# A change to a kernel

A Trainium2 kernel in raw Bass. Each change is traced through the code before it is run; then its result is given, and at the end why.

## The inputs

The reference program's inputs, by name, type and shape:

~~~text
L0_attn_a_hidden_states: float32 [8, 1024, 128]
L0_attn_a_conv_w: float32 [128, 4]
L0_attn_a_Wq: float32 [128, 64]
L0_attn_a_Wk: float32 [128, 64]
L0_attn_a_Wv: float32 [128, 128]
L0_attn_a_Wb: float32 [128, 4]
L0_attn_a_Wg: float32 [128, 128]
L0_attn_a_norm_w: float32 [32]
L0_attn_a_Wo: float32 [128, 128]
L0_attn_b_W_rkv: float32 [128, 384]
L0_attn_b_b_rkv: float32 [384]
L0_attn_b_W_o: float32 [128, 128]
L0_attn_b_b_o: float32 [128]
L0_attn_b_nu_log: float32 [128]
L0_attn_b_gamma_log: float32 [128]
L0_ffn_router_w: float32 [8, 128]
L0_ffn_w_fc: float32 [8, 128, 512]
L0_ffn_b_fc: float32 [8, 512]
L0_ffn_w_proj: float32 [8, 512, 128]
L0_ffn_b_proj: float32 [8, 128]
~~~

## The kernel

This version passes the check below. Parts that the changes do not touch are left out, as marked.

~~~python
from contextlib import ExitStack
import concourse.bass as bass
from concourse import mybir
F32 = mybir.dt.float32
F32R = mybir.dt.float32r
U32 = mybir.dt.uint32
ALU = mybir.AluOpType
ACT = mybir.ActivationFunctionType
AXX = mybir.AxisListType.X
P = 128
D = 128
HEADS = 4
DK = 16
DKP = 32
DV = 32
RH = DV + DK
C = 32
# ... lines 18 to 23 left out
def bc(ap, axis, n):
    v = ap.unsqueeze(axis)
    shape = list(v.shape)
    shape[axis] = n
    return v.to_broadcast(shape)
class Chain:
    def __init__(self, eng, sem):
        self.eng, self.sem, self.base, self.k = eng, sem, 0, 0
    def mark(self, ins):
        ins.then_inc(self.sem, 1)
        self.k += 1
        return self.k
    def link(self, ins):
        self.mark(ins)
        self.wait()
    def wait(self, k=None):
        self.eng.wait_ge(self.sem, self.base + (self.k if k is None else k))
    def enter(self, i, per):
        self.done, self.per, self.k = self.base + self.k, per, 0
        self.base = i * per + self.done
    def leave(self, n):
        assert self.k == self.per, f"{self.k} links in the body, {self.per} stated"
        self.base, self.k = self.done + n * self.per, 0
def hybrid_kernel(nc, ap, out, phases=4):
    assert phases == 4
    B, L, _ = ap["hidden"].shape
    NB = B * L // P
    BPB = L // P
    E, _, HID = ap["w_fc"].shape
    HC = HID // P
    GB = 4
    GT = GB * P
    HB = GB // 2
    HT = HB * P
    N_HALVES = (2 * B * L - E) // HT + E
    N_FULL = (N_HALVES - E) // 2
# ... lines 60 to 65 stand in the diff
    ROW = D + 2 * E
    TO = D + E
    IR = 8
    OR = 4
    WB = 4 * HID + 2 * E
    BF, BP, OH = 4 * HID, 4 * HID + HC, 4 * HID + E
    XB = 4
    GPB = BPB // GB
    assert GPB == 2 and B == 2 * Q and L == B * P
    CG = BPB // 2
    NCK = L // C
# ... lines 77 to 80 left out
    with ctx:
        delta_ctx = ExitStack()
        def sb(name, shape, dt=F32):
            return ctx.enter_context(nc.sbuf_tensor(name, [P] + shape, dt))
# ... lines 85 to 96 left out
        iota8 = sb("iota8", [E])
        ids = sb("ids", [NB])
        first = sb("first", [E])
        restart = sb("restart", [E, BPB])
        steps = sb("steps", [NST])
        tiles = sb("tiles", [NT])
        filler = sb("filler", [ROW])
        ones_row = sb("ones_row", [P])
# ... lines 105 to 118 left out
        before = sb("before", [P])
# ... lines 120 to 143 left out
        run = sb("run", [2, E, BPB])
# ... lines 145 to 147 left out
        slot_u = sb("slot_u", [2, 2, BPB], U32)
# ... lines 149 to 184 left out
        oT = sb1("oT", [GT])
        def flat(v):
            return v.rearrange("p s t -> p (s t)")
        def diagonal_blocks(t, i, what):
            start, dims = {
                "ml": (0, [[C, i], [1, i]]),
                "row": (C * i, [[1, i]]),
                "row out": (i, [[C, i]]),
            }[what]
            return bass.AP(tensor=t[:, :, :].tensor, offset=t[:, :, :].offset + start,
                           ap=[list(t[:, :, :].ap[0]), [SUB * C + SUB, 2]] + dims)
        delta_ctx.close()
        n_e = sb("n_e", [E])
        over = sb("over", [E, NST])
        pairs = sb("pairs", [E])
        took_to = sb("took_to", [E])
        took = sb("took", [E])
        halves = sb("halves", [E])
# ... lines 203 to 208 stand in the diff
        row0 = sb("row0", [E])
        in_e = sb("in_e", [NT, E])
        in_f = sb("in_f", [NT, E])
        tab = sb("tab", [2, NT])
        tab_u = sb("tab_u", [2, NT], U32)
        end_u = sb("end_u", [E], U32)
        hidf = sb("hidf", [2, HC, GT])
        lin_ctx = ExitStack()
        lin = lin_ctx.enter_context(nc.sbuf_tensor("lin", [P, 4, L], F32))
        l_yT, l_r0, l_r1, l_x = (lin[:, k, :] for k in range(4))
# ... lines 219 to 222 left out
        rs1 = lin_ctx.enter_context(nc.sbuf_tensor("rs1", [P, 2 * L], F32))
        l_oT = lin_ctx.enter_context(nc.sbuf_tensor("l_oT", [P, 2, GT], F32))
        lin_ctx.close()
        fin_ctx = ExitStack()
        fin = fin_ctx.enter_context(nc.sbuf_tensor("fin", [P, B - 1, 2 * L], F32))
        fin_ctx.close()
        wb = sb("wb", [XB, WB], F32R)
        xt = sb("xt", [XB, GB, ROW])
        yTh = sb("yTh", [2, GT], F32R)
        yTl = sb("yTl", [2, GT], F32R)
        hidh = sb("hidh", [2, HC, GT], F32R)
        hidl = sb("hidl", [2, HC, GT], F32R)
        out_t = sb("out_t", [2, GT])
# ... lines 236 to 238 left out
        idt = sb("idt", [IR, GB], U32)
# ... lines 240 to 250 left out
        xs = nc.dram_tensor("xs", [SPARE + GT, ROW], F32, kind="Internal").ap()
        res = [nc.dram_tensor(f"res{m}", [2 * B * L, D], F32, kind="Internal").ap() for m in range(2)]
        SEMS = {}
        def s(name):
            if name not in SEMS:
                SEMS[name] = sem(name)
            return SEMS[name]
# ... lines 258 to 291 left out
        R_VAR = 10
# ... lines 293 to 301 left out
        R_SEND = (25, 23, 32, 33)
        SLOTS = 42
        BK_O, BK_P, BK_B, BK_A = 4, 5, 6, 7
        def route_banks(g):
            return (BK_P,) * 4 if g < B else (0, 0, 1, 1)
        WS0, QS0, KV0 = 0, 2 * DV, 0
# ... lines 308 to 313 stand in the diff
        N_PREP = 2 * E
# ... lines 315 to 321 stand in the diff
            if k in short_at:
                column.append(N_FULL + short_at[k])
            else:
                column.append(fulls)
                fulls += 1
        def blocks_of(t):
            return GB if column[t % NT] < N_FULL else HB
        def puts(t, p):
            return sum(blocks_of(k) for k in range(t) if k % OR == p)
        def prep_in(sp, k):
            e, kind = divmod(k, 2)
            if k >= 1:
                sp.wait_ge(s("p_lo"), k)
            src = ap["w_proj"][e].rearrange("(c p) n -> p c n", p=P) if kind else ap["w_fc"][e]
            dst = raw[:, :].rearrange("p (c n) -> p c n", c=HC) if kind else raw[:, :]
            sp.dma_start(dst, src).then_inc(s("p_in"), 16)
        @block.sync
        def _(sp):
            def load_groups(k):
                g0, g1 = LOADS[k]
                for r in range(2):
                    for j in range(Q):
                        src = ap["hidden"][Q * r + j, g0 * P:g1 * P, :].rearrange("(c t) d -> t c d", t=C)
                        sp.dma_start(x_rows(j, g0, g1, r), src).then_inc(s(f"x_in{k}"), 16)
# ... lines 346 to 355 left out
            with nc.allow_non_contiguous_dma(reason="a few hundred 4-byte elements, once"):
                for dst, src in loads:
                    sp.dma_start(dst, src).then_inc(s("w_in"), 16)
            for k in range(1, len(LOADS)):
                sp.wait_ge(s(f"x_in{k - 1}"), 16 * B)
                load_groups(k)
            prep_in(sp, 0)
            for k in range(N_PREP):
                e, kind = divmod(k, 2)
                sp.wait_ge(s("p_lo"), k + 1)
                sp.dma_start(wblob[e, :, kind * 2 * HID:(kind + 1) * 2 * HID],
                             hl[:, :, :].rearrange("p z f -> p (z f)").bitcast(F32)).then_inc(s("p_out"), 16)
                if k + 1 < N_PREP:
                    prep_in(sp, k + 1)
            sp.wait_ge(s("setup_sb"), 1)
            with nc.allow_non_contiguous_dma(reason="64 bytes a partition and expert, once"):
                sp.dma_start(wblob.rearrange("e p w -> p e w")[:, :, 4 * HID:WB], cst[:, :, :]).then_inc(s("p_cst"), 16)
            sp.wait_ge(s("fillers"), 1)
            sp.dma_start(xs[SPARE:SPARE + GT, :].rearrange("(p j) c -> p j c", j=GB), bc(filler[:, :], 1, GB)).then_inc(s("spare"), 16)
# ... lines 375 to 408 stand in the diff
                    sp.dma_start(xt[:, b, 0:nb], xs[bass.ds(row, nb * P), :].rearrange("(p j) c -> p j c", j=nb))\
                        .then_inc(sm(f"x{b}"), 16)
                    if t >= t0 + ahead:
                        weights(t)
            def results_sync(m):
                for p in range(OR):
                    sp.wait_ge(s(f"moe_put{p}"), 16 * puts((m + 1) * NT, p))
                for b in range(m * B, (m + 1) * B):
                    at, landed, _ = results_at(b)
                    if 2 <= b < B:
                        sp.wait_ge(s("r_took"), b - 1)
                    for k in range(2):
                        by_row = res[m][k * B * L:(k + 1) * B * L, :].rearrange("(p n) c -> p n c", p=P)
                        sp.dma_start(rs[at][:, k], by_row[:, b % B * BPB:(b % B + 1) * BPB, :]).then_inc(s(landed), 16)
# ... lines 423 to 426 left out
            sp.wait_ge(s("stored"), 16 * B * (B // 2))
        @block.gpsimd
        def _(pool):
# ... lines 430 to 433 left out
            pool.memset(ones_row[:, :], 1.0)
# ... lines 435 to 437 left out
            pool.affine_select(out=ident[:, :], in_=ident[:, :], compare_op=ALU.not_equal, fill=1.0,
                               base=0, pattern=[[-1, P]], channel_multiplier=1)
            t_diag = t_p[:, :, :]
            pool.affine_select(out=t_diag, in_=t_diag, compare_op=ALU.not_equal, fill=1.0,
                               base=0, pattern=[[1, C], [-1, C]], channel_multiplier=0)
            pool.iota(iota8[:, :], pattern=[[1, E]], base=0, channel_multiplier=0,
                      allow_small_or_imprecise_dtypes=True)
            pool.iota(first[:, :], pattern=[[CAP, E]], base=0, channel_multiplier=0,
                      allow_small_or_imprecise_dtypes=True)
            pool.iota(steps[:, :], pattern=[[HT, NST]], base=0, channel_multiplier=0,
                      allow_small_or_imprecise_dtypes=True)
            pool.iota(tiles[:, 0:N_FULL], pattern=[[1, N_FULL]], base=0, channel_multiplier=0,
                      allow_small_or_imprecise_dtypes=True)
            pool.iota(tiles[:, N_FULL:NT], pattern=[[1, N_SHORT]], base=0, channel_multiplier=0,
                      allow_small_or_imprecise_dtypes=True)
            pool.iota(ids[:, :], pattern=[[1, NB]], base=0, channel_multiplier=NB, allow_small_or_imprecise_dtypes=True)
# ... lines 454 to 456 left out
            ch.link(pool.memset(filler[:, :], 0.0))
            pool.affine_select(out=before[:, :], in_=before[:, :], compare_op=ALU.is_ge, fill=0.0,
                               base=-1, pattern=[[1, P]], channel_multiplier=-1)
            pool.memset(restart[:, :, 0:1], 0.0)
            pool.iota(filler[:, TO:TO + E], pattern=[[0, E]], base=2 * B * L, channel_multiplier=0,
                      allow_small_or_imprecise_dtypes=True)
            ch.link(pool.affine_select(out=cst[:, :, E:2 * E], in_=cst[:, :, E:2 * E], compare_op=ALU.not_equal, fill=1.0,
                                       base=0, pattern=[[1, E], [-1, E]], channel_multiplier=0))
            ch.eng.sem_inc(s("fillers"), 1)
            for q in range(Q):
                r = slice(C * q, C * q + C)
                ins = pool.affine_select(out=m_p[r, :], in_=m_p[r, :], compare_op=ALU.is_ge, fill=0.0,
                                         base=0, pattern=[[1, C]], channel_multiplier=-1)
# ... lines 470 to 523 left out
            def moe_pool(m):
                def sm(name):
                    return s(f"moe_{name}")
                for t in range(m * NT, (m + 1) * NT):
                    pool.wait_ge(sm("row"), t + 1)
                    for j in range(blocks_of(t)):
                        pool.indirect_dma_start(
                            res[m][:, :], bass.IndirectOffsetOnAxis(idt[:, t % IR, j:j + 1], 0),
                            orow[:, t % OR, j, :], None, bounds_check=2 * B * L - 1, oob_is_err=False).then_inc(sm(f"put{t % OR}"), 16)
# ... lines 533 to 549 left out
        def _(ve):
# ... lines 551 to 553 left out
            def variances(n0, nb, var_sem, y_sem, y_at, stats=stats, mv=mv, rstd=rstd, shift=shift):
# ... lines 555 to 563 left out
                ve.tensor_scalar(rstd[:, 0:nb], mv[:, 0:nb, 1], LN_EPS, None, ALU.add).then_inc(s(var_sem), 1)
# ... lines 565 to 574 left out
            def stage_a(g, t):
# ... lines 576 to 584 left out
                for k, (dst, c0, h0) in enumerate(((kn[:, g % 3], 0, 0), (qn[:, :, :], KW, HEADS))):
                    if t == A_KN + k:
                        ve.wait_ge(s("d_rn"), g + 1)
                        ve.tensor_tensor(dst.rearrange("p n (h d) -> p n h d", d=DK),
                                         kqv[:, :, c0:c0 + KW].rearrange("p n (h d) -> p n h d", d=DK),
                                         bc(rn[:, :, h0:h0 + HEADS], 3, DK), ALU.mult).then_inc(s("d_kn"), 1)
# ... lines 591 to 602 left out
                if t == A_RK:
                    ve.wait_ge(s("d_kn"), 2 * g + 1)
                    ve.tensor_tensor(R[:, g % 2, :, :, DV:RH], kn[:, g % 3].rearrange("p n (h d) -> p n h d", d=DK),
                                     bc(beta[:, :, :], 3, DK), ALU.mult).then_inc(s("d_R"), 1)
                if t in A_GRAM:
                    c = A_GRAM.index(t)
                    ve.wait_ge(s("d_gram"), g * CG + c + 1)
                    both = slice(2 * c, 2 * c + 2)
# ... lines 611 to 613 left out
                    ve.tensor_tensor(gp[:, g % 3, both].rearrange("p n (a h) t -> p (n a) h t", h=2), grams[:, :, :, 1],
                                     bc(bc(m_p[:, :], 1, 2), 1, 4), ALU.mult).then_inc(s("d_gp"), 1)
            def row_of_inverse(g, t, step):
# ... lines 617 to 620 left out
                if 1 <= i < C and step == 0:
                    if i == 1:
                        ve.wait_ge(s("d_np"), g + 1)
                    else:
                        ch.wait(marks["row"])
# ... lines 626 to 639 left out
            def stage_b(g, t):
                if t == B_TC:
                    ch.wait(marks["row"])
# ... lines 643 to 646 left out
            def stage_c(g, t):
                for c in range(CG):
                    k = t - C_AT[c]
                    at = g * CG + c
                    both = slice(2 * c, 2 * c + 2)
                    def by_pair(v):
                        return v.rearrange("p n (a d) -> p (n a) d", d=2 * DV)
                    if k == C_V:
                        ve.wait_ge(s("d_ws"), at + 1)
                        ve.wait_ge(s("d_uw"), at + 1)
                        ve.tensor_tensor(by_pair(vp[:, at % 2]), by_pair(u[:, g % 2, both]), ps[:, 0:4, WS0:WS0 + 2 * DV],
                                         ALU.subtract).then_inc(s("d_vp"), 1)
                    if k == C_S and at + 1 < NCK:
                        ve.wait_ge(s("d_kv"), at + 1)
                        for h in range(2):
                            cols = slice(DV * h, DV * h + DV)
# ... lines 663 to 671 left out
            def post(g, half, t):
# ... lines 673 to 675 left out
                if t == P_SS[half]:
                    ve.wait_ge(s("d_osq"), g * GPB + half + 1)
                    ch.link(ve.tensor_reduce(ro[:, half], osq[:, :, :].rearrange("p n (h d) -> p (n h) d", d=DV),
                                             AXX, ALU.add))
                    ve.tensor_scalar(ro[:, half], ro[:, half], 1.0 / DV, RMS_EPS, ALU.mult, ALU.add)\
                        .then_inc(s("d_oss"), 1)
                if t == P_GATE[half]:
                    marks["gs"] = ch.mark(ve.tensor_tensor(gs4, gs4, o4, ALU.mult))
                if t == P_O[half]:
                    ch.wait(marks["gs"])
                    ve.wait_ge(s("d_ro"), g * GPB + half + 1)
                    ve.tensor_tensor(o4.rearrange("p n (h d) -> p (n h) d", d=DV),
                                     gs4.rearrange("p n (h d) -> p (n h) d", d=DV),
                                     bc(ro[:, half], 2, DV), ALU.mult).then_inc(s("d_og"), 1)
                if t == P_X[half]:
                    ve.wait_ge(s("d_out"), g * GPB + half + 1)
                    xg = x[:, g * BPB + half * GB:g * BPB + (half + 1) * GB, :]
                    ve.tensor_tensor(xg, xg, ps[:, BK_P, :].rearrange("p (n c) -> p n c", n=GB), ALU.add)\
                        .then_inc(s("d_x"), 1)
            def route_variances(g):
                if g >= B:
                    ve.wait_ge(s("l_x"), (g - B + 2) * GPB)
                variances(g % B * BPB, BPB, "moe_var", "moe_y", g * BPB, r_stats, r_mv, r_rstd, r_shift)
            def choose(g):
# ... lines 700 to 706 left out
                k = ch.mark(ins)
                ve.tensor_tensor(dlt[:, :], top[:, :, 1], top[:, :, 0], ALU.subtract).then_inc(s("moe_dlt"), 1)
                ch.wait(k)
                ch.link(ve.tensor_copy(idxf[:, :, :], idx[:, :, 0:2]))
                for k in range(2):
                    ins = ve.tensor_tensor(oh[:, k], bc(iota8[:, :], 1, BPB), bc(idxf[:, :, k], 2, E), ALU.is_equal)
                ch.link(ins)
                ve.tensor_tensor(hit[:, :, :], oh[:, 0], oh[:, 1], ALU.add).then_inc(s("moe_hit"), 1)
            def weigh(g):
# ... lines 716 to 720 left out
                for k in range(2):
                    ins = ve.tensor_tensor(ohw[:, k], oh[:, k], bc(w12[:, k, :], 2, E), ALU.mult)
                ch.link(ins)
                ch.mark(ve.tensor_tensor(ysc[:, g % 2, :, D:D + E], ohw[:, 0], ohw[:, 1], ALU.add))
                ch.mark(ve.scalar_tensor_tensor(ysc[:, g % 2, :, TO:TO + E], oh[:, 1], float(B * L),
                                                bc(ids[:, g % B * BPB:(g % B + 1) * BPB], 2, E), ALU.mult, ALU.add))
            def place(g):
# ... lines 728 to 730 left out
                base = first[:, :] if g % B == 0 else run[:, 1 - g % 2, :, BPB - 1]
                ch.link(ve.tensor_tensor(tot[:, :, 0], tot[:, :, 0], base, ALU.add))
                ch.link(ve.tensor_tensor_scan(run[:, g % 2].rearrange("p e n -> p (e n)"),
                                              restart[:, :, :].rearrange("p e n -> p (e n)"),
                                              tot[:, :, :].rearrange("p e n -> p (e n)"), 0.0, ALU.mult, ALU.add))
                ch.link(ve.tensor_tensor(pos[:, :, :], run[:, g % 2], total, ALU.subtract))
                ch.link(ve.tensor_tensor(pos[:, :, :], pos[:, :, :],
                                         ps[:, route_banks(g)[3], 0:BPB * E].rearrange("p (n e) -> p e n", n=BPB), ALU.add))
                ch.link(ve.tensor_tensor(at[:, :, :, :], oh[:, :, :, :],
                                         bc(pos[:, :, :].rearrange("p e n -> p n e"), 1, 2), ALU.mult))
                ch.link(ve.tensor_reduce(slot[:, :, :], at[:, :, :, :], AXX, ALU.add))
# ... lines 742 to 751 stand in the diff
                    weigh(g)
                if t == R_PLACE:
                    place(g)
            def prep_low(i, t):
                k = prep_piece(i, t)
                if k is not None:
                    ve.wait_ge(s("p_hi"), k + 1)
                    ve.tensor_tensor(hl[:, 1, :], raw[:, :], hl[:, 0, :].bitcast(F32), ALU.subtract)\
# ... lines 760 to 762 left out
            for h in range(2):
                ch.link(ve.tensor_reduce(mcol[:, h, :], by_head[:, h], AXX, ALU.add))
                ve.tensor_reduce(head_of[:, h, 0:1], mcol[:, h, :], AXX, ALU.add).then_inc(s("masks"), 1)
            ve.memset(S[:, 0], 0.0).then_inc(s("d_S"), 1)
            for i in range(-3, B + 1):
                for t in range(SLOTS):
# ... lines 769 to 778 left out
                        stage_r(i - 1, t)
                    if state:
                        post(i, 0, t)
                    if inverse:
                        stage_b(i + 1, t)
                    if 0 <= i + 2 < B:
# ... lines 785 to 832 stand in the diff
                def tokens_low(t):
                    ve.wait_ge(sm("yh"), t + 1)
                    if t >= 2:
                        ve.wait_ge(sm("fc"), (t - 1) * HC)
                    n = blocks_of(t) * P
                    ve.tensor_tensor(yTl[:, t % 2, 0:n], ps[:, 4, 0:n], yTh[:, t % 2, 0:n].bitcast(F32), ALU.subtract)\
                        .then_inc(sm("yl"), 1)
                def weights(t):
                    b = t % XB
                    ve.wait_ge(sm(f"w{b}"), 16 * (t // XB + 1))
                    ve.wait_ge(sm(f"x{b}"), 16 * (t // XB + 1))
                    if t >= IR:
                        ve.wait_ge(sm(f"put{t % OR}"), 16 * puts(t - IR + 1, t % OR))
                    n = blocks_of(t)
                    own = bc(bc(wb[:, b, OH:OH + E].bitcast(F32), 1, 2), 1, n)
                    ch.link(ve.tensor_tensor(wsel[:, 0:n], xt[:, b, 0:n, D:ROW].rearrange("p j (z e) -> p j z e", z=2),
                                             own, ALU.mult))
                    ch.link(ve.tensor_reduce(wts[:, t % IR, 0:n], wsel[:, 0:n], AXX, ALU.add))
                    ve.tensor_copy(idt[:, t % IR, 0:n], wts[:, t % IR, 0:n, 1]).then_inc(sm("wts"), 1)
                def hidden_low(t, c):
# ... lines 853 to 855 left out
                    n = blocks_of(t) * P
                    if c >= 2:
                        ch.link(ve.tensor_copy(hidh[:, t % 2, c, 0:n], hidf[:, t % 2, c, 0:n]))
                    ve.tensor_tensor(hidl[:, t % 2, c, 0:n], hidf[:, t % 2, c, 0:n], hidh[:, t % 2, c, 0:n].bitcast(F32), ALU.subtract)\
                        .then_inc(sm("lo"), 1)
                def rows(t):
                    ve.wait_ge(sm("oT2"), t + 1)
                    if t >= OR:
                        ve.wait_ge(sm(f"put{t % OR}"), 16 * puts(t - OR + 1, t % OR))
                    n = blocks_of(t)
                    ve.tensor_tensor(orow[:, t % OR, 0:n], ps[:, 6, 0:n * P].rearrange("p (j c) -> p j c", j=n),
                                     bc(wts[:, t % IR, 0:n, 0], 2, D), ALU.mult).then_inc(sm("row"), 1)
                t0, t1 = m * NT, (m + 1) * NT
# ... lines 869 to 874 stand in the diff
                    for c in range(HC):
                        if t < t1:
# ... lines 877 to 885 stand in the diff
                ve.wait_ge(s(landed), count)
                xb = x[:, b % B * BPB:(b % B + 1) * BPB, :]
                ch.link(ve.tensor_tensor(rs[at][:, 0], rs[at][:, 0], rs[at][:, 1], ALU.add))
                ins = ve.tensor_tensor(xb, xb, rs[at][:, 0], ALU.add)
                ins.then_inc(s("r_took"), 1)
                ve.wait_ge(s("r_took"), b + 1)
            def linrec_vector():
                def residual(b):
                    for half in range(GPB):
                        ve.wait_ge(s("l_out"), b * GPB + half + 1)
                        xg = x[:, bass.ds(b * BPB + half * GB, GB), :]
                        ve.tensor_tensor(xg, xg, ps[:, 3 + 3 * half, :].rearrange("p (n c) -> p n c", n=GB), ALU.add)\
                            .then_inc(s("l_x"), 1)
# ... lines 899 to 901 left out
                def scans(b):
                    p = b % 2
                    for half in range(GPB):
                        ve.wait_ge(s("l_k"), b * GPB + half + 1)
                        here = slice(Q * half, Q * half + Q)
# ... lines 907 to 911 left out
                    ch.mark(ve.tensor_tensor_scan(flat(l_u1), flat(l_dec), flat(l_kv), 0.0, ALU.mult, ALU.add))
                    ch.link(ve.tensor_tensor_scan(flat(l_u2), flat(l_dec), flat(l_k[p]), 0.0, ALU.mult, ALU.add))
                def ratio(b):
                    p = b % 2
                    if b + 1 < B:
                        ch.mark(ve.tensor_copy(l_k[1 - p][:, :, 0:1], l_u2[:, :, P:P + 1]))
# ... lines 918 to 920 left out
                    ch.mark(ve.tensor_copy(l_kv[:, :, 0], carry[:, :]))
# ... lines 922 to 927 left out
                    ve.tensor_tensor(l_x.rearrange("p (c q t) -> p c q t", c=CG, t=C),
# ... lines 929 to 937 left out
                for b in range(B + 2):
                    if b >= 2:
                        weigh(B + b - 2)
                        place(B + b - 2)
                    if b + 1 < B:
                        next_rows(b + 1)
# ... lines 944 to 956 stand in the diff
        @block.scalar
        def _(act):
            loads = [
                (b_rkv[:, :], ap["b_rkv"].rearrange("(t p) -> p t", p=P)),
                (nu_col[:, :], ap["nu_log"].rearrange("(p a) -> p a", a=1)),
# ... lines 962 to 994 left out
            def stage_a(g, t):
# ... lines 996 to 1007 left out
                if 0 <= half < GPB:
                    hb = slice(half * GB, (half + 1) * GB)
# ... lines 1010 to 1069 left out
            def route_turned(g):
                for half in range(GPB):
                    act.wait_ge(s("moe_yT"), g * GPB + half + 1)
                    act.copy(yTf[:, half * GT:(half + 1) * GT], ps[:, route_banks(g)[half], :]).then_inc(s("moe_yf"), 1)
# ... lines 1074 to 1083 left out
            def prep_high(i, t):
                k = prep_piece(i, t)
                if k is not None:
                    act.wait_ge(s("p_in"), 16 * (k + 1))
                    if k >= 1:
                        act.wait_ge(s("p_out"), 16 * k)
# ... lines 1090 to 1113 left out
            def moe_scalar(m):
                def sm(name):
                    return s(f"moe_{name}")
                def tokens_high(t):
# ... lines 1118 to 1120 left out
                    n = blocks_of(t) * P
                    act.copy(yTh[:, t % 2, 0:n], ps[:, 4, 0:n]).then_inc(sm("yh"), 1)
                def hidden(t, c):
# ... lines 1124 to 1128 left out
                    b_col = wb[:, t % XB, BF + c:BF + c + 1].bitcast(F32)
                    n = blocks_of(t) * P
# ... lines 1131 to 1134 left out
                def outputs(t):
# ... lines 1136 to 1138 left out
                    n = blocks_of(t) * P
                    act.activation(out_t[:, t % 2, 0:n], ps[:, 5, 0:n], ACT.Identity, bias=wb[:, t % XB, BP:BP + 1].bitcast(F32))\
                        .then_inc(sm("oT"), 1)
                t0, t1 = m * NT, (m + 1) * NT
                tokens_high(t0)
                for t in range(t0, t1 + 1):
                    if t + 1 < t1:
                        tokens_high(t + 1)
                    for c in range(HC):
                        if t < t1:
# ... lines 1149 to 1155 stand in the diff
            with nc.allow_non_contiguous_dma(reason="128 4-byte elements, once"):
                act.dma_start(bo_col[:, :], ap["b_o"].rearrange("(p a) -> p a", a=1)).then_inc(s("l_w"), 16)
            moe_scalar(0)
            def linrec_scalar():
                def rows(b):
                    act.wait_ge(s("l_rstd"), b + 1)
                    normalise(b * BPB, lambda j: y[:, j, :], rstd, shift, "l_y")
                def turned(b):
                    for half in range(GPB):
                        act.wait_ge(s("l_T"), b * GPB + half + 1)
                        act.copy(l_yT[:, half * GT:(half + 1) * GT].rearrange("p (j c t) -> p c j t", j=Q, t=C),
                                 ps[:, 0, :].rearrange("p (c j t) -> p c j t", c=CG, t=C)).then_inc(s("l_yT"), 1)
                def gates(b):
                    p = b % 2
                    for half in range(GPB):
                        hs = slice(half * GT, half * GT + GT)
# ... lines 1172 to 1219 left out
        def _(pe):
# ... lines 1221 to 1276 left out
            def apply(g, late, t):
                for k in range(2):
                    c = 2 * late + k
                    at = g * CG + c
                    if t == UW[late][k]:
# ... lines 1282 to 1284 left out
                        pe.wait_ge(s("d_kqv"), min(g + 2 + late, B) * BPB)
# ... lines 1286 to 1302 left out
            def chunk(g, c, k):
# ... lines 1304 to 1315 left out
                if k == C_KV:
                    pe.wait_ge(s("d_vp"), at + 1)
                    pe.wait_ge(s("d_oq"), at + 1)
                    if at + 1 < NCK:
                        for a in range(4):
                            for j in range(Q):
                                cols = slice(2 * DK * (a % 2), 2 * DK * (a % 2) + 2 * DK)
# ... lines 1323 to 1339 left out
            def post(g, half, t):
                if t == P_T[half]:
                    pe.wait_ge(s("moe_slot"), g if half == 0 else max(g - 1, 0))
                    pe.wait_ge(s("d_og"), g * GPB + half + 1)
                    pe.wait_ge(s("d_x"), g * GPB + half)
# ... lines 1345 to 1353 left out
            def route_turn(g):
                for half in range(GPB):
                    pe.wait_ge(s("moe_yf"), g * GPB + half)
                    if g < B:
                        pe.wait_ge(s("d_x"), (g + 1) * GPB)
                    else:
                        pe.wait_ge(s("l_x"), (g - B + 2) * GPB)
# ... lines 1361 to 1411 left out
            def moe_tensor(m):
                def sm(name):
                    return s(f"moe_{name}")
                def turn(t):
                    pe.wait_ge(sm(f"x{t % XB}"), 16 * (t // XB + 1))
# ... lines 1417 to 1421 left out
                def up(t):
                    b, n = t % XB, blocks_of(t) * P
                    pe.wait_ge(sm(f"w{b}"), 16 * (t // XB + 1))
# ... lines 1425 to 1445 left out
                def back(t):
                    pe.wait_ge(sm("oT"), t + 1)
                    if t >= 1:
                        pe.wait_ge(sm("row"), t)
# ... lines 1450 to 1452 left out
                t0, t1 = m * NT, (m + 1) * NT
# ... lines 1454 to 1464 left out
            def linrec_tensor():
# ... lines 1466 to 1475 left out
                def inputs(b, half):
                    pe.wait_ge(s("l_yT"), b * GPB + half + 1)
                    if b >= 1:
                        pe.wait_ge(s("l_kv"), (b - 1) * GPB + half + 1)
                        pe.wait_ge(s("l_x"), b * GPB)
# ... lines 1481 to 1498 left out
                pe.sem_inc(s("l_x"), GPB)
# ... lines 1500 to 1531 left out
def kernel(**inputs):
# ... lines 1533 to 1537 left out
    for short, name in _NAMES.items():
        a = np.ascontiguousarray(inputs[name])
        arrays[f"in_{short}"] = a
        aps[short] = nc.dram_tensor(f"in_{short}", a.shape, F32, kind="ExternalInput").ap()
# ... lines 1542 to 1545 left out
~~~

## The check

Each version is built for the chip and then run in the instruction-level simulator with its race detector on. The run must end, and the outputs must be finite and agree with the reference within bounds. A version can fail by a data race, a semaphore race, a deadlock, NaN or inf, wrong values, a read of memory that it has not written, or a refusal by the build. The simulator fills memory that was never written with NaN and refuses most reads of bytes that still belong to an earlier tile.

## Change 1, to the kernel above

~~~diff
--- before.py
+++ after.py
@@ -60,6 +60,9 @@
     N_SHORT = N_HALVES - 2 * N_FULL
     assert N_SHORT >= E
     NT = N_FULL + N_SHORT
+    N_EARLY = 8
+    N_LATE = N_FULL - N_EARLY
+    assert (2 * (B - 1) * L - E * (GT - 1)) // GT >= N_EARLY
     NST = B * L // HT
     CAP = B * L + HT
     SPARE = E * CAP
@@ -203,6 +206,8 @@
         q_end = sb("q_end", [E])
         q_at = sb("q_at", [E])
         row1 = sb("row1", [E])
+        base = sb("base", [E])
+        tab1_u = sb("tab1_u", [2, N_EARLY], U32)
         t_e = sb("t_e", [E])
         t_end = sb("t_end", [E])
         t_at = sb("t_at", [E])
@@ -308,6 +313,7 @@
         def rows_of(k):
             return slice(C * k, C * k + C)
         N_W = 17
+        TABLE_AT = 2
         LOADS = ((0, 1), (1, 2), (2, 4), (4, 6), (6, 8))
         def x_rows(j, g0, g1, r):
             return x_g[rows_of(j), g0:g1, :, r, :].rearrange("p g c d -> p (g c) d")
@@ -315,7 +321,7 @@
         PREP = (16, 38)
         def prep_piece(i, t):
             return 2 * (i + 2) + PREP.index(t) if t in PREP and 0 <= i + 2 < E else None
-        short_at = {round(j * (NT - 1) / (N_SHORT - 1)): j for j in range(N_SHORT)}
+        short_at = {N_EARLY + round(j * (NT - 1 - N_EARLY) / (N_SHORT - 1)): j for j in range(N_SHORT)}
         assert len(short_at) == N_SHORT
         column, fulls = [], 0
         for k in range(NT):
@@ -375,34 +381,49 @@
             def moe_sync(m):
                 def sm(name):
                     return s(f"moe_{name}")
-                sp.wait_ge(sm("ends"), m + 1)
-                for e in range(E):
-                    end = sp.value_load(end_u[0:1, e:e + 1], min_val=0, max_val=SPARE - HT)
-                    sp.dma_start(xs[bass.ds(end, HT), :].rearrange("(p j) c -> p j c", j=HB), bc(filler[:, :], 1, HB))\
-                        .then_inc(sm("filled"), 16)
-                if m == 0:
-                    sp.wait_ge(s("p_out"), 16 * N_PREP)
-                    sp.wait_ge(s("p_cst"), 16)
+                def fill_ends():
+                    sp.wait_ge(sm("ends"), m + 1)
+                    for e in range(E):
+                        end = sp.value_load(end_u[0:1, e:e + 1], min_val=0, max_val=SPARE - HT)
+                        sp.dma_start(xs[bass.ds(end, HT), :].rearrange("(p j) c -> p j c", j=HB), bc(filler[:, :], 1, HB))\
+                            .then_inc(sm("filled"), 16)
+                def entry(row, t):
+                    k = column[t - m * NT]
+                    return tab1_u[0:1, row, k:k + 1] if k < N_EARLY else tab_u[0:1, row, k:k + 1]
                 def weights(t):
-                    b, k = t % XB, column[t - m * NT]
-                    e = sp.value_load(tab_u[0:1, 1, k:k + 1], min_val=0, max_val=E - 1)
+                    b = t % XB
+                    e = sp.value_load(entry(1, t), min_val=0, max_val=E - 1)
                     if t >= XB:
                         sp.wait_ge(sm("wts"), t - XB + 1)
                         sp.wait_ge(sm("oT"), t - XB + 1)
                     sp.dma_start(wb[:, b, :].bitcast(F32), wblob[bass.ds(e, 1)].rearrange("a p w -> p (a w)"))\
                         .then_inc(sm(f"w{b}"), 16)
-                t0, ahead = m * NT, 2
-                sp.wait_ge(sm("tab"), m + 1)
+                def sent(p, groups):
+                    sp.wait_ge(sm(f"sent{p}"), 16 * 2 * BPB * groups)
+                t0, ahead, fill_at = m * NT, 2, 4
+                if m == 0:
+                    sp.wait_ge(s("p_out"), 16 * N_PREP)
+                    sp.wait_ge(s("p_cst"), 16)
+                    sp.wait_ge(s("d_x"), GPB * B)
+                else:
+                    sp.wait_ge(s("l_x"), GPB * (B + 1))
+                sp.wait_ge(sm("tab1"), m + 1)
                 for t in range(t0, t0 + ahead):
                     weights(t)
-                sp.wait_ge(sm("filled"), 16 * E * (m + 1))
-                for p in range(2):
-                    sp.wait_ge(sm(f"sent{p}"), 16 * 2 * BPB * (B // 2) * (m + 1))
-                if m == 0:
-                    sp.wait_ge(s("spare"), 16)
+                sent(0, (m + 1) * B // 2)
+                sent(1, (m + 1) * B // 2 - 1)
                 for t in range(t0, t0 + NT):
-                    b, k, nb = t % XB, column[t - t0], blocks_of(t)
-                    row = sp.value_load(tab_u[0:1, 0, k:k + 1], min_val=0, max_val=SPARE)
+                    b, nb = t % XB, blocks_of(t)
+                    if t - t0 == fill_at:
+                        fill_ends()
+                    if t - t0 == N_EARLY - ahead:
+                        sp.wait_ge(sm("tab"), m + 1)
+                    if t - t0 == N_EARLY:
+                        sp.wait_ge(sm("filled"), 16 * E * (m + 1))
+                        sent(1, (m + 1) * B // 2)
+                        if m == 0:
+                            sp.wait_ge(s("spare"), 16)
+                    row = sp.value_load(entry(0, t), min_val=0, max_val=SPARE)
                     if t >= XB:
                         sp.wait_ge(sm("T"), t - XB + 1)
                         sp.wait_ge(sm("wts"), t - XB + 1)
@@ -742,10 +763,79 @@
                 if g >= 2:
                     ve.wait_ge(s(f"moe_sent{g % 2}"), 16 * 2 * BPB * (g // 2))
                 ve.tensor_copy(slot_u[:, g % 2], slot[:, :, :]).then_inc(s("moe_slot"), 1)
+            def count_steps(have, base_row, what):
+                ch.link(ve.tensor_tensor(n_e[:, :], have, base_row, ALU.subtract))
+                ch.link(ve.tensor_tensor(over[:, :, :], bc(steps[:, :], 1, E), bc(n_e[:, :], 2, NST), what))
+            def spans(cols, ks, at_e, end_e):
+                n = cols.stop - cols.start
+                ve.tensor_tensor(in_e[:, cols, :], bc(tiles[:, ks], 2, E), bc(at_e[:, :], 1, n), ALU.is_ge)
+                return ve.tensor_tensor(in_f[:, cols, :], bc(tiles[:, ks], 2, E), bc(end_e[:, :], 1, n), ALU.is_ge)
+            def rows_of_tiles(cols, ks, size, row_e):
+                n = cols.stop - cols.start
+                return ve.scalar_tensor_tensor(in_f[:, cols, :], bc(tiles[:, ks], 2, E), float(size), bc(row_e[:, :], 1, n),
+                                               ALU.mult, ALU.add)
+            def tile_experts(cols, n):
+                ch.link(ve.tensor_tensor(in_e[:, cols, :], in_e[:, cols, :], in_f[:, cols, :], ALU.subtract))
+                ch.link(ve.tensor_tensor(in_f[:, cols, :], in_e[:, cols, :], bc(iota8[:, :], 1, n), ALU.mult))
+                ch.link(ve.tensor_reduce(tab[:, 1, cols], in_f[:, cols, :], AXX, ALU.add))
+            def tile_rows(cols):
+                ch.link(ve.tensor_tensor(in_f[:, cols, :], in_f[:, cols, :], in_e[:, cols, :], ALU.mult))
+                ch.link(ve.tensor_reduce(tab[:, 0, cols], in_f[:, cols, :], AXX, ALU.add))
+            early = slice(0, N_EARLY)
+            late = slice(N_EARLY, N_FULL)
+            short = slice(N_FULL, NT)
+            def early_table(m):
+                count_steps(run[:, B % 2, :, BPB - 1], first[:, :], ALU.is_le)
+                ch.link(ve.tensor_reduce(t_e[:, :], over[:, :, 2:NST].rearrange("p e (k z) -> p e k z", z=2)[:, :, :, 0],
+                                         AXX, ALU.add))
+                ch.link(ve.tensor_tensor_scan(t_end[:, :], ones_row[:, 0:E], t_e[:, :], 0.0, ALU.mult, ALU.add))
+                ve.tensor_scalar(took_to[:, :], t_end[:, :], float(N_EARLY), None, ALU.min)
+                ch.link(ve.tensor_tensor(t_at[:, :], t_end[:, :], t_e[:, :], ALU.subtract))
+                ch.link(ve.tensor_scalar(took[:, :], t_at[:, :], float(N_EARLY), None, ALU.min))
+                ch.link(ve.tensor_tensor(took[:, :], took_to[:, :], took[:, :], ALU.subtract))
+                ve.scalar_tensor_tensor(row0[:, :], t_at[:, :], float(-GT), first[:, :], ALU.mult, ALU.add)
+                ve.scalar_tensor_tensor(base[:, :], took[:, :], float(GT), first[:, :], ALU.mult, ALU.add)
+                ch.link(spans(early, early, t_at, t_end))
+                tile_experts(early, N_EARLY)
+                ch.link(rows_of_tiles(early, early, GT, row0))
+                tile_rows(early)
+                ve.tensor_copy(tab1_u[:, :, :], tab[:, :, early]).then_inc(s("moe_tab1"), 1)
+            def route_table(m):
+                last = run[:, 1 - B % 2, :, BPB - 1]
+                ve.tensor_copy(end_u[:, :], last).then_inc(s("moe_ends"), 1)
+                count_steps(last, base[:, :], ALU.is_lt)
+                ve.tensor_reduce(t_e[:, :], over[:, :, :], AXX, ALU.add)
+                ch.link(ve.tensor_reduce(pairs[:, :], over[:, :, :].rearrange("p e (k z) -> p e k z", z=2)[:, :, :, 1],
+                                         AXX, ALU.add))
+                ch.link(ve.tensor_tensor_scan(t_end[:, :], ones_row[:, 0:E], pairs[:, :], 0.0, ALU.mult, ALU.add))
+                ve.tensor_scalar(took_to[:, :], t_end[:, :], float(N_LATE), None, ALU.min)
+                ch.link(ve.tensor_tensor(t_at[:, :], t_end[:, :], pairs[:, :], ALU.subtract))
+                ch.link(ve.tensor_scalar(took[:, :], t_at[:, :], float(N_LATE), None, ALU.min))
+                ch.link(ve.tensor_tensor(took[:, :], took_to[:, :], took[:, :], ALU.subtract))
+                ve.scalar_tensor_tensor(row0[:, :], t_at[:, :], float(-GT), base[:, :], ALU.mult, ALU.add)
+                ve.scalar_tensor_tensor(row1[:, :], took[:, :], float(GT), base[:, :], ALU.mult, ALU.add)
+                ch.link(ve.scalar_tensor_tensor(halves[:, :], took[:, :], -2.0, t_e[:, :], ALU.mult, ALU.add))
+                ch.link(ve.tensor_tensor_scan(q_end[:, :], ones_row[:, 0:E], halves[:, :], 0.0, ALU.mult, ALU.add))
+                ch.link(ve.tensor_tensor(q_at[:, :], q_end[:, :], halves[:, :], ALU.subtract))
+                ve.tensor_scalar(row0[:, :], row0[:, :], float(-SPARE), None, ALU.add)
+                ch.link(ve.scalar_tensor_tensor(row1[:, :], q_at[:, :], float(-HT), row1[:, :], ALU.mult, ALU.add))
+                ch.mark(ve.tensor_scalar(row1[:, :], row1[:, :], float(-SPARE), None, ALU.add))
+                spans(late, slice(0, N_LATE), t_at, t_end)
+                ch.link(spans(short, short, q_at, q_end))
+                both = slice(N_EARLY, NT)
+                tile_experts(both, NT - N_EARLY)
+                rows_of_tiles(late, slice(0, N_LATE), GT, row0)
+                ch.link(rows_of_tiles(short, short, HT, row1))
+                tile_rows(both)
+                ch.link(ve.tensor_scalar(tab[:, 0, both], tab[:, 0, both], float(SPARE), None, ALU.add))
+                ve.tensor_copy(tab_u[:, :, both], tab[:, :, both]).then_inc(s("moe_tab"), 1)
             def stage_r(g, t):
                 if t == R_VAR:
                     ve.wait_ge(s("d_x"), (g + 1) * GPB)
                     route_variances(g)
+                if t == R_VAR + 1 and g == B - 1:
+                    ve.wait_ge(s("p_out"), 16 * N_PREP)
+                    early_table(0)
                 if t == R_CHOOSE:
                     choose(g)
                 if t == R_WEIGH:
@@ -785,48 +875,6 @@
                         stage_a(i + 2, t)
                     if 0 <= i + 3 < B:
                         stage_l(i + 3, t)
-            def route_table(m):
-                def sm(name):
-                    return s(f"moe_{name}")
-                def table():
-                    last = run[:, 1 - B % 2, :, BPB - 1]
-                    ve.tensor_copy(end_u[:, :], last).then_inc(sm("ends"), 1)
-                    ch.link(ve.tensor_tensor(n_e[:, :], last, first[:, :], ALU.subtract))
-                    ch.link(ve.tensor_tensor(over[:, :, :], bc(steps[:, :], 1, E), bc(n_e[:, :], 2, NST), ALU.is_lt))
-                    ve.tensor_reduce(t_e[:, :], over[:, :, :], AXX, ALU.add)
-                    ch.link(ve.tensor_reduce(pairs[:, :], over[:, :, :].rearrange("p e (k z) -> p e k z", z=2)[:, :, :, 1],
-                                             AXX, ALU.add))
-                    ch.link(ve.tensor_tensor_scan(t_end[:, :], ones_row[:, 0:E], pairs[:, :], 0.0, ALU.mult, ALU.add))
-                    ve.tensor_scalar(took_to[:, :], t_end[:, :], float(N_FULL), None, ALU.min)
-                    ch.link(ve.tensor_tensor(t_at[:, :], t_end[:, :], pairs[:, :], ALU.subtract))
-                    ch.link(ve.tensor_scalar(took[:, :], t_at[:, :], float(N_FULL), None, ALU.min))
-                    ch.link(ve.tensor_tensor(took[:, :], took_to[:, :], took[:, :], ALU.subtract))
-                    ve.scalar_tensor_tensor(row0[:, :], t_at[:, :], float(-GT), first[:, :], ALU.mult, ALU.add)
-                    ve.scalar_tensor_tensor(row1[:, :], took[:, :], float(GT), first[:, :], ALU.mult, ALU.add)
-                    ch.link(ve.scalar_tensor_tensor(halves[:, :], took[:, :], -2.0, t_e[:, :], ALU.mult, ALU.add))
-                    ch.link(ve.tensor_tensor_scan(q_end[:, :], ones_row[:, 0:E], halves[:, :], 0.0, ALU.mult, ALU.add))
-                    ch.link(ve.tensor_tensor(q_at[:, :], q_end[:, :], halves[:, :], ALU.subtract))
-                    ve.tensor_scalar(row0[:, :], row0[:, :], float(-SPARE), None, ALU.add)
-                    ch.link(ve.scalar_tensor_tensor(row1[:, :], q_at[:, :], float(-HT), row1[:, :], ALU.mult, ALU.add))
-                    ch.mark(ve.tensor_scalar(row1[:, :], row1[:, :], float(-SPARE), None, ALU.add))
-                    for cols, at_e, end_e in ((slice(0, N_FULL), t_at, t_end), (slice(N_FULL, NT), q_at, q_end)):
-                        n = cols.stop - cols.start
-                        ve.tensor_tensor(in_e[:, cols, :], bc(tiles[:, cols], 2, E), bc(at_e[:, :], 1, n), ALU.is_ge)
-                        ins = ve.tensor_tensor(in_f[:, cols, :], bc(tiles[:, cols], 2, E), bc(end_e[:, :], 1, n), ALU.is_ge)
-                    ch.link(ins)
-                    ch.link(ve.tensor_tensor(in_e[:, :, :], in_e[:, :, :], in_f[:, :, :], ALU.subtract))
-                    ch.link(ve.tensor_tensor(in_f[:, :, :], in_e[:, :, :], bc(iota8[:, :], 1, NT), ALU.mult))
-                    ch.link(ve.tensor_reduce(tab[:, 1], in_f[:, :, :], AXX, ALU.add))
-                    for cols, size, row_e in ((slice(0, N_FULL), GT, row0), (slice(N_FULL, NT), HT, row1)):
-                        n = cols.stop - cols.start
-                        ins = ve.scalar_tensor_tensor(in_f[:, cols, :], bc(tiles[:, cols], 2, E), float(size),
-                                                      bc(row_e[:, :], 1, n), ALU.mult, ALU.add)
-                    ch.link(ins)
-                    ch.link(ve.tensor_tensor(in_f[:, :, :], in_f[:, :, :], in_e[:, :, :], ALU.mult))
-                    ch.link(ve.tensor_reduce(tab[:, 0], in_f[:, :, :], AXX, ALU.add))
-                    ch.link(ve.tensor_scalar(tab[:, 0], tab[:, 0], float(SPARE), None, ALU.add))
-                    ve.tensor_copy(tab_u[:, :, :], tab[:, :, :]).then_inc(sm("tab"), 1)
-                table()
             def moe_vector(m):
                 def sm(name):
                     return s(f"moe_{name}")
@@ -869,6 +917,8 @@
                 weights(t0)
                 tokens_low(t0)
                 for t in range(t0, t1 + 2):
+                    if t - t0 == TABLE_AT:
+                        route_table(m)
                     if t + 1 < t1:
                         weights(t + 1)
                         tokens_low(t + 1)
@@ -877,9 +927,6 @@
                             hidden_low(t, c)
                         if c == 1 and t >= t0 + 2:
                             rows(t - 2)
-            ve.wait_ge(s("d_x"), GPB * B)
-            ve.wait_ge(s("p_out"), 16 * N_PREP)
-            route_table(0)
             moe_vector(0)
             def add_results(b):
                 at, landed, count = results_at(b)
@@ -944,13 +991,14 @@
                     if 1 <= b <= B:
                         residual(b - 1)
                         route_variances(B + b - 1)
+                    if b == B:
+                        early_table(1)
                     if b < B:
                         scans(b)
                         ratio(b)
                     if 1 <= b <= B:
                         choose(B + b - 1)
             linrec_vector()
-            route_table(1)
             moe_vector(1)
             for b in range(B, 2 * B):
                 add_results(b)
@@ -1149,7 +1197,7 @@
                             hidden(t, c)
                     if t > t0:
                         outputs(t - 1)
-            act.wait_ge(s("moe_tab"), 1)
+            act.wait_ge(s("d_x"), GPB * B)
             for dst, src in ((w_rkv[:, :], ap["W_rkv"]), (w_o[:, :], ap["W_o"]),
                              ):
                 act.dma_start(dst, src).then_inc(s("l_w"), 16)
~~~

### Trace

1. Hunks in order.
 - Constants: `N_EARLY = 8`, `N_LATE`, one assert.
 - SBUF: `base`, `tab1_u` (32 + 64 bytes if E = 8).
 - `TABLE_AT = 2`; `short_at` starts at column 8.
 - `moe_sync`: `fill_ends` moves to tile 4; entries come from `tab1_u` or `tab_u`; the waits on `sent0/1`, `filled`, `spare` and `tab` are split; waits on `d_x` or `l_x` and on `tab1` are added.
 - Vector: `early_table` is new, `route_table` is rewritten, and `stage_r` calls `early_table(0)` at slot 11 of group B-1.
 - Old `route_table` and its waits on `d_x` and `p_out` are removed. The table is now called inside `moe_vector` at tile 2.
 - `early_table(1)` runs in the linear recurrence at `b == B`.
 - Scalar: the wait on `moe_tab` becomes `d_x >= GPB * B`.

2. Numbers. C = 32 gives Q = 4 if Q is P/C; then B = 8, L = 1024, BPB = 8. E = 8 is suggested by `iota8`. GT = 512, HT = 256, N_HALVES = 16376//256 + 8 = 71, N_FULL = 31, N_SHORT = 9, NT = 40, N_LATE = 23, NST = 32. The assert is (14336 - 4088)//512 = 20 >= 8, true. `short_at` is 8 + round(31j/8), nine distinct columns from 8 to 39, so columns 0 to 7 are full tiles 0 to 7. `entry` therefore reads `tab1_u` for the first eight tiles exactly.

3. Does `early_table` read the right counts? It reads `run[:, B % 2]` = `run[:, 0]`. Group 6 wrote it at `i = 7`, and group 14 writes it in `place(14)` at `b = 8`, before the call in that iteration. The scan is under `ch.link`. Group 7 or 15 writes `run[:, 1]`, which `route_table` reads. Both are right.

4. Is the early arithmetic right? `over[:, :, 2:32]` has 30 columns, a legal 15 x 2 split. Index 0 picks steps 512, 1024, up to 7680, and `is_le` counts complete 512-row tiles; an expert holds at most 7168 rows then. At least 20 complete tiles exist, so all eight columns have one expert. Row = 512 * (tile - t_at) + first. No spare offset is needed. Late: `base` is first plus 512 * took, and the remaining halves are at most 71 - 16 = 55 = 2 * 23 + 9. `tiles[0:23]` and the short tiles, which begin at 0, match `t_at` and `q_at`. SPARE = 67584 is exact in fp32. Closed.

5. Links inside the tables. `took_to` is followed by linked `t_at` and `took` before use; `row0` and `base` by linked `spans`; `t_e` by linked `pairs`. Each unmarked write precedes a linked instruction on the same engine; the DVE queue is strict FIFO, and the Trainium skill says the DRAIN between is not a visibility fence but one intervening op or a semaphore removes the stale read. `base` is read two tiles later. The first operation of the `in_e` pair has a second after it and a link. Closed.

6. `n_e`, `over`, `tab` and the others are allocated after `delta_ctx.close()`, so they may overlie delta buffers. Does `early_table(0)` write while those are live? Slot 10 of group 7 executes `ve.wait_ge(s("d_x"), (g + 1) * GPB)` = 16, all of the delta output, and slot 11 adds `p_out >= 16 * N_PREP`. These are the two removed guards. The remaining route work uses buffers shared by `choose`, `weigh` and `place` with groups 8 to 15. Their declarations are mostly left out. `run` and `slot_u` use `sb`, outside `delta_ctx`.

7. Does sync write `wb` and `xt` too soon? For m = 0 it waits `p_out`, `p_cst`, `d_x >= 16` and `tab1`. For m = 1 the buffers of `lin_ctx` overlie them: it waits `l_x >= GPB * (B + 1)` = 18. `pe.sem_inc(s("l_x"), GPB)` supplies 2 and eight residuals supply 16, so the last residual is required. The scans and ratios of `b = 7` precede it on Vector, and `tab1` is later still. `rs1` is read before then by `next_rows`. Closed as far as printed.

8. Are early `xs` rows landed? `sent(0, 4)` covers groups 0, 2, 4, 6; `sent(1, 3)` covers 1, 3, 5. Can group 7's increments meet the second wait? `ve.wait_ge(s(f"moe_sent{g % 2}"), 16 * 2 * BPB * (g // 2))` holds group 7's slots until all three groups of that parity landed, so 768 is made of groups 1, 3, 5 only. For m = 1 the values are 8 and 7 groups, with the same hold for group 15.

9. Can group 7's scatter or the fills touch rows an early tile reads? Early tiles end below the group-6 count; group 7 writes from there to `last`; fills start at `last`. The rows are disjoint. Before the change, fills and group 7's scatter already ran unordered on `xs`, which fits a detector working on actual addresses. Late tiles wait `filled`, `sent(1, 4)` and `spare` at tile 8. Closed.

10. Deadlock? Sync blocks on `ends` at tile 4, having issued tiles 0 to 3. Vector reaches `route_table` at iteration 2 after `weights(2)`, `tokens_low(2)` and `hidden_low` of tiles 0 and 1, needing only tiles 0 to 2. It increments `ends` and `tab`. Sync then fills, passes `tab` at tile 6 and `filled` at tile 8. `early_table` needs no result of the `moe_sync` of its own m; `p_out` comes before `moe_sync(0)`. No cycle appears.

11. Reuse of the tables. Are `tab1_u` or `end_u` of m = 0 still read when m = 1 writes? Vector's `weights(t)` waits `w` and `x` of all 40 tiles, whose DMAs follow sync's `value_load` instructions. Those reads precede. Within m = 1, `route_table` rewrites only the columns of `tab` from 8 on, and the copy to `tab1_u` reads columns 0 to 7. Closed.

12. PSUM. Without the `tab` wait, TensorE may start tiles while Vector places group 7 or 15. For m = 0 `place(7)` reads bank 5, and the down product in bank 5 needs `hidl`, which Vector makes after `place(7)`. Bank 4 belongs to earlier delta work, finished under `d_x`. For m = 1 `place(15)` reads bank 1, and `up(0)` could write there if it started on `yTh` alone. If it waits on `yl`, `tokens_low` stands after `place(15)` and closes it. The waits after `w{b}` in `up`, and its banks, are left out, so this stays unsettled. The Trainium skill says such a same-bank overlap would be a collision.

13. Scalar's wait. `d_x` does not imply `p_out` for the last preparation DMA. It matters only if `w_rkv`, `w_o` or `bo_col` overlies `hl` or `raw`; those declarations are left out. The last piece is made at `i = 5`, long before `d_x` reaches 16, so only a formal missing order is possible.

14. Operands: slices, broadcasts and fp32-to-uint32 copies are SBUF forms already used. `base` inside `place` is a local name and does not disturb the buffer. Space growth is 96 bytes.

15. Weighing: the printed table, rows, counts and tile order agree. The riskiest new access is the early read of `xs` beside the last group's scatter; `sent(1, (m + 1) * B // 2 - 1)` and the disjoint rows close it. Left over are the unseen waits of `up` and the place of `w_rkv`; either would be a race. The forecast is a pass, with a data race as the main alternative.

Verdict before the run: it passes the check (chance of passing: 67 in 100).

### Result

The version passed the check. It also gave the right result on a Trainium2 chip.

## Why change 1 passed

A near version deadlocked:

~~~text
DeadlockException: Deadlock detected!
simulate(): machine quiescent with 14 timeline(s) still parked — deadlock:
  Core 0: DVE waits for ACT, ACT waits for DVE.
  Core 0: DVE is stuck at I-7688 (TensorTensor, kernel.py:886): moe_yh (Sem194) is 0 and must be >= 1. ACT I-12228 (TensorCopy, kernel.py:1170) would add 1, but comes 3 instructions after I-12224, where ACT is stuck; 79 more instructions would add to it.
  Core 0: ACT is stuck at I-12224 (DMACopy, kernel.py:1203): moe_tab (Sem130) is 0 and must be >= 1. DVE I-7781 (TensorCopy, kernel.py:831) would add 1, but comes 54 instructions after I-7688, where DVE is stuck; 1 more instruction would add to it.
[cut]
~~~

From that version to this one:

~~~diff
--- before.py
+++ after.py
@@ -1198,5 +1198,5 @@
                     if t > t0:
                         outputs(t - 1)
-            act.wait_ge(s("moe_tab"), 1)
+            act.wait_ge(s("d_x"), GPB * B)
             for dst, src in ((w_rkv[:, :], ap["W_rkv"]), (w_o[:, :], ap["W_o"]),
                              ):
~~~

The easiest place to break was the Scalar queue. Change 1 moves `route_table(0)` from before `moe_vector(0)` into its loop, at `if t - t0 == TABLE_AT`. The `moe_tab` increment at the end of `route_table` therefore comes after the first `tokens_low(t0)`, which begins `ve.wait_ge(sm("yh"), t + 1)`. Only Scalar's `tokens_high` adds to `moe_yh`, and it runs inside `moe_scalar(0)`, after the wait that guards the `w_rkv` and `w_o` loads.

The near version kept `act.wait_ge(s("moe_tab"), 1)` there. Its message shows the ring: DVE at I-7688 needs `moe_yh` >= 1, which I-12228 would supply. ACT is stuck at I-12224, needing `moe_tab` >= 1, which I-7781 would supply, 54 instructions after I-7688.

The passing line, `act.wait_ge(s("d_x"), GPB * B)`, waits for 16. Vector's own `post` increments reach that count earlier: `stage_r` at `R_VAR` for `g == B - 1` waits for the same 16, before `moe_vector(0)`. In the old kernel `route_table(0)` stood before `moe_vector(0)`, so the old wait closed no ring.

The rule comes from code and message: a wait holds back everything later on its engine, so its increment must not depend on that later work.

The trace in hindsight. The forecast was right, but the pass was not shown on the axis that mattered. Step 10, the deadlock step, follows only sync and Vector. Its "needing only tiles 0 to 2" holds for the tiles, but it leaves out that Vector needs `moe_yh` for them from Scalar, behind Scalar's changed wait. Step 13 weighs only the order against `p_out` that the new wait does not give, and does not ask what the wait holds back: that wait also decides whether `tokens_high` is reached, as the near version shows. The recounted numbers hold, among them 71, 31, 9, 40, 768 and 18.

Step 2 took Q and E partly by inference. Steps 6, 12 and 13 rested on left-out declarations or waits. The pass finds no fault in the simulated schedule from step 12's bank 1 doubt or step 13's missing order; the chip gave the right result too.

To carry over. When an increment moves later on one engine, find every wait on that semaphore in the other engines, and check whether the moved increment now follows a wait for something those engines produce after their own wait.
